# A change to a kernel

A Trainium2 kernel in raw Bass. Each change is traced through the code before it is run; then its result is given, and at the end why.

## The inputs

From the reference program:

~~~python
kernel_name = 'mk_seq_postln_d2_jaxref_r8_ebc5c9'
~~~

The reference program's inputs, by name, type and shape:

~~~text
L0_attn_x: float32 [16, 256, 128]
L0_attn_W_in: float32 [256, 128]
L0_attn_b_in: float32 [256]
L0_attn_conv_w: float32 [256, 1, 4]
L0_attn_conv_b: float32 [256]
L0_attn_W_x: float32 [64, 256]
L0_attn_b_x: float32 [64]
L0_attn_W_dt: float32 [64, 256]
L0_attn_b_dt: float32 [64]
L0_attn_A_log: float32 [64]
L0_attn_D_mat: float32 [64, 256]
L0_attn_W_out: float32 [128, 256]
L0_attn_b_out: float32 [128]
L0_ffn_router_gate: float32 [8, 128]
L0_ffn_w_gate: float32 [8, 512, 128]
L0_ffn_router_up: float32 [8, 128]
L0_ffn_w_up: float32 [8, 512, 128]
L0_ffn_router_down: float32 [8, 512]
L0_ffn_w_down: float32 [8, 128, 512]
L1_attn_ln_gamma: float32 [128]
L1_attn_ln_beta: float32 [128]
L1_attn_W_in: float32 [512, 128]
L1_attn_conv_w: float32 [256, 1, 4]
L1_attn_conv_b: float32 [256]
L1_attn_W_out: float32 [128, 256]
L1_attn_A: float32 [16, 16]
L1_attn_Bm: float32 [16, 256]
L1_attn_Cm: float32 [16, 256]
L1_ffn_Wqkv: float32 [6, 128, 3072]
L1_ffn_q_scale: float32 [6, 64]
L1_ffn_k_scale: float32 [6, 64]
L1_ffn_Wo: float32 [6, 1024, 128]
L1_ffn_ln_g: float32 [6, 128]
L1_ffn_ln_b: float32 [6, 128]
L1_ffn_W1: float32 [6, 128, 682]
L1_ffn_b1: float32 [6, 682]
L1_ffn_W2: float32 [6, 341, 128]
L1_ffn_b2: float32 [6, 128]
~~~

## The kernel

This version passes the check below. Parts that the changes do not touch are left out, as marked.

~~~python
from contextlib import ExitStack
import numpy as np
import concourse.bass as bass
from concourse import mybir
F32 = mybir.dt.float32
BF16 = mybir.dt.bfloat16
I32 = mybir.dt.int32
U32 = mybir.dt.uint32
ALU = mybir.AluOpType
ACT = mybir.ActivationFunctionType
AX = mybir.AxisListType
NSEQ, L, D, P = 16, 256, 128, 128
T = L // P
DI = 256
CI = DI // P
TAPS = 4
S0, S1 = 64, 16
NE, FI = 8, 512
CF = FI // P
DEPTH, HEADS, HD, WIN = 6, 16, 64, 32
NW = L // WIN
NG = 4
KEYS = 2 * WIN
HALF = D // 2
HC = 3
EPS = 1e-5
ROUNDS = 3
RS = 1 + 4 * ROUNDS
VRS = 3 + 3 * ROUNDS
MAGIC = float(0x5F3759DF)
class Steps:
    def __init__(self, ctx, nc, name, steps):
        self.sem = ctx.enter_context(nc.semaphore(name))
        self.index, k = {}, 0
        for s in steps.split():
            s, _, m = s.partition("*")
            k += int(m or 1)
            self.index[s] = k
        self.per = k
    def passed(self, n):
        return n * self.per
    def at(self, step, n, back=0):
        return n * self.per + (self.index[step] - back)
def later(n):
    return not isinstance(n, int) or n > 0
def each_sequence(eng, body):
    body(0)
    with eng.Fori(1, NSEQ) as s:
        body(s)
def at_rest(eng):
    eng.nop(nofuse=True)
def newton_rsqrt(eng, st, n, step, y, var, h, t):
    def own(k):
        count = st.at(step, n, RS - k)
        if not isinstance(count, int) or count > 0:
            eng.wait_ge(st.sem, count)
            at_rest(eng)
# ... lines 58 to 70 left out
    def own(k):
        v.wait_ge(st.sem, st.at(step, n, VRS - k))
# ... lines 73 to 84 left out
def layernorm_stats(v, st, n, src, stats, mv, step_in):
    for t in range(T):
        v.bn_stats(stats[:, t, :], src(t)).then_inc(st.sem, 1)
    v.wait_ge(st.sem, st.at(step_in + "bn", n))
    at_rest(v)
    for t in range(T):
        v.bn_aggr(mv[:, t, :], stats[:, t, :]).then_inc(st.sem, 1)
def rsqrt_seed(v, st, n, pre, var, bits):
    v.tensor_scalar(bits, var, 1, None, ALU.logical_shift_right).then_inc(st.sem, 1)
    v.wait_ge(st.sem, st.at(pre + "sh", n))
    v.tensor_scalar(bits, bits, -1.0, MAGIC, ALU.mult, ALU.add).then_inc(st.sem, 1)
def program(nc, I, out):
    top = ExitStack()
    with top:
        X = top.enter_context(nc.sbuf_tensor("X", [P, NSEQ, T, D], F32))
        ident = top.enter_context(nc.sbuf_tensor("ident", [P, P], F32))
# ... lines 101 to 104 left out
def tools(nc):
    ctx = ExitStack()
    def sb(name, shape, dt=F32):
        return ctx.enter_context(nc.sbuf_tensor(name, shape, dt))
    def ps(name, shape, dt=F32):
        return ctx.enter_context(nc.psum_tensor(name, shape, dt))
    return ctx, sb, ps
def ssm_phase(nc, I, X, ident):
    ctx, sb, ps = tools(nc)
    with ctx:
# ... lines 115 to 152 left out
        loaded = ctx.enter_context(nc.semaphore("a_loaded"))
        xl = ctx.enter_context(nc.semaphore("a_xl"))
        pset = ctx.enter_context(nc.semaphore("a_pset"))
        vset = ctx.enter_context(nc.semaphore("a_vset"))
        aset = ctx.enter_context(nc.semaphore("a_aset"))
        gset = ctx.enter_context(nc.semaphore("a_gset"))
        pe = Steps(ctx, nc, "a_pe", "xt u y")
        va = Steps(ctx, nc, "a_va", "pre rel wx om dbx scan res bn*2 ag*2 ve sh sd out*2")
        aa = Steps(ctx, nc, "a_aa", "xpad abs exp ln dA")
        ga = Steps(ctx, nc, "a_ga", f"stage rs*{RS}")
        LOADS = 11
        block = ctx.enter_context(nc.Block())
        @block.sync
        def _(e):
            for dst, src in [(ident[:, :], I["ident"]), (win[:, :, :], I["a_win"]), (wxd[:, :, :], I["a_wxd"]),
                             (cw[:, :, :], I["a_cw"]), (bias_in[:, :, :], I["a_bias_in"]), (svec[:, :], I["a_svec"]),
                             (dmt[:, :, :], I["a_dmt"]), (wot[:, :, :], I["a_wot"]), (bout[:, :], I["a_bout"]),
                             (ind[:, :], I["ind"]), (ones[:, :], I["ones"])]:
                e.dma_start(dst, src).then_inc(loaded, 16)
            e.dma_start(X[:, :, :, :], I["x"]).then_inc(xl, 16)
# ... lines 173 to 176 left out
            def sequence(s):
                if later(s):
                    e.wait_ge(pe.sem, pe.passed(s))
                at_rest(e)
                e.tensor_copy(xst[:, 0, :], X[:, s, :, :].rearrange("p t d -> p (t d)")).then_inc(ga.sem, 1)
                e.wait_ge(va.sem, va.at("sd", s))
                at_rest(e)
                newton_rsqrt(e, ga, s, "rs", y[:, :], ve[:, :], h[:, :], tt[:, :])
# ... lines 185 to 285 left out
def moe_phase(nc, I, X, ident):
    ctx, sb, ps = tools(nc)
    with ctx:
# ... lines 289 to 323 left out
        loaded = ctx.enter_context(nc.semaphore("b_loaded"))
        route = "mx*{0} ix*{0} xf df sm p0 p1 oh*{0} o2*{0} cb"
        pr_ = Steps(ctx, nc, "b_pe_r", f"xt lg ct*{2 * NE}")
        vr = Steps(ctx, nc, "b_dve_r", "lc " + route.format(2 * T) + f" xc*{T * 2 * NE}")
        ar = Steps(ctx, nc, "b_act_r", f"xT ex ctc*{2 * NE}")
        gr = Steps(ctx, nc, "b_pool_r", "st")
        pm_ = Steps(ctx, nc, "b_pe_m", "g*2 u ld d0 d1")
        vm = Steps(ctx, nc, "b_dve_m", "gu lc " + route.format(T) + f" acc0*{NE} acc1*{NE} bn*2 ag*2 ve nw*{VRS} out*2")
        am_ = Steps(ctx, nc, "b_act_m", "sig*2 ex")
        LOADS = 6
        block = ctx.enter_context(nc.Block())
        def passes(run, eng):
            run((0, 0), None)
            run((1, 1), (0, 0))
            with eng.Fori(0, (NSEQ - 2) // 2) as i:
                for p in range(2):
                    n = 2 * i + (2 + p)
                    run((n, p), (n - 1, 1 - p))
            run(None, (NSEQ - 1, 1))
        @block.sync
        def _(e):
            for dst, src in [(rgu[:, :], I["b_rgu"]), (iota[:, :], I["iota"]), (rd[:, :, :], I["b_rd"]),
                             (wg[:, :, :], I["b_wg"]), (wu[:, :, :], I["b_wu"]), (wd[:, :, :], I["b_wd"])]:
                e.dma_start(dst, src).then_inc(loaded, 16)
        @block.gpsimd
        def _(e):
            def run(R, M):
                if R:
                    n, p = R
                    if not isinstance(n, int) or n >= 2:
                        e.wait_ge(vm.sem, vm.at("acc1", n - 2))
                        at_rest(e)
                    e.tensor_copy(xst[p][:, :], X[:, n, :, :].rearrange("p t d -> p (t d)")).then_inc(gr.sem, 1)
            passes(run, e)
# ... lines 358 to 388 left out
            def run(R, M):
                if R:
                    n, p = R
                    e.wait_ge(pr_.sem, pr_.at("lg", n))
                    e.tensor_copy(lg[:, 0:2 * T, :], pm[1][:, 0:2 * T * NE].rearrange("p (j n) -> p j n", n=NE))\
                        .then_inc(vr.sem, 1)
                    top2(vr, ar, n, 0, 2 * T)
                    for x in range(2 * NE):
                        for t in range(T):
                            j = 2 * t + x // NE
                            e.tensor_scalar(xc[:, t, x, :], xst[p][:, t * D:(t + 1) * D], cb[:, j, x % NE:x % NE + 1],
                                            None, ALU.mult).then_inc(vr.sem, 1)
                if M:
                    m, p = M
                    e.wait_ge(am_.sem, am_.at("sig", m))
                    e.wait_ge(pm_.sem, pm_.at("u", m))
                    e.tensor_tensor(it[:, :, :].rearrange("p c l -> p (c l)"), pu[:, :], sig[:, :], ALU.mult).then_inc(vm.sem, 1)
                    e.wait_ge(pm_.sem, pm_.at("ld", m))
                    e.tensor_copy(lg[:, 2 * T:3 * T, :], pm[1][:, 0:T * NE].rearrange("p (j n) -> p j n", n=NE))\
                        .then_inc(vm.sem, 1)
                    top2(vm, am_, m, 2 * T, 3 * T)
                    for t in range(T):
                        e.wait_ge(pm_.sem, pm_.at(f"d{t}", m))
                        for x in range(NE):
                            if x:
                                e.wait_ge(vm.sem, vm.at(f"acc{t}", m, NE - x))
                            e.scalar_tensor_tensor(acc[:, t, :], pdown[t][:, x * D:(x + 1) * D], cb[:, 2 * T + t, x:x + 1],
                                                   acc[:, t, :] if x else xst[p][:, t * D:(t + 1) * D],
                                                   ALU.mult, ALU.add).then_inc(vm.sem, 1)
                    e.wait_ge(vm.sem, vm.at("acc1", m))
                    layernorm_stats(e, vm, m, lambda t: acc[:, t, :], stats, mv, "")
                    e.wait_ge(vm.sem, vm.at("ag", m))
                    e.tensor_scalar(ve[:, :], mv[:, :, 1], EPS, None, ALU.add).then_inc(vm.sem, 1)
                    vector_rsqrt(e, vm, m, "nw", y[:, :], ve[:, :], h[:, :], tt[:, :])
                    e.wait_ge(vm.sem, vm.at("nw", m))
                    for t in range(T):
                        e.tensor_scalar(X[:, m, t, :], acc[:, t, :], mv[:, t, 0:1], y[:, t:t + 1], ALU.subtract, ALU.mult)\
                            .then_inc(vm.sem, 1)
# ... lines 427 to 429 left out
            def run(R, M):
                if R:
                    n, p = R
                    e.wait_ge(pr_.sem, pr_.at("xt", n))
                    e.activation(xT[:, :], pm[0][:, 0:L], ACT.Copy).then_inc(ar.sem, 1)
                    e.wait_ge(vr.sem, vr.at("df", n))
                    e.activation(ex[:, 0:2 * T], df[:, 0:2 * T], ACT.Exp).then_inc(ar.sem, 1)
                if M:
                    m, q = M
                    for j in range(2):
                        e.wait_ge(pm_.sem, pm_.at("g", m, 1 - j))
                        if j == 0 and later(m):
                            e.wait_ge(vm.sem, vm.at("gu", m - 1))
                        e.activation(sig[:, j * 512:(j + 1) * 512], pg[:, j * 512:(j + 1) * 512], ACT.Silu).then_inc(am_.sem, 1)
                if R:
                    for x in range(2 * NE):
                        e.wait_ge(pr_.sem, pr_.at("ct", n, 2 * NE - 1 - x))
                        e.activation(xcT[p][:, x, :], pm[x % 2][:, 0:L], ACT.Copy).then_inc(ar.sem, 1)
                if M:
                    e.wait_ge(vm.sem, vm.at("df", m))
                    e.activation(ex[:, 2 * T:3 * T], df[:, 2 * T:3 * T], ACT.Exp).then_inc(am_.sem, 1)
            passes(run, e)
        @block.tensor
        def _(e):
            e.wait_ge(loaded, 16 * LOADS)
            def run(R, M):
# ... lines 456 to 464 left out
                def r_lg():
                    if R:
                        n, p = R
                        e.wait_ge(ar.sem, ar.at("xT", n))
                        if not isinstance(n, int) or n >= 2:
                            e.wait_ge(vm.sem, vm.at("lc", n - 2))
                        for t in range(T):
# ... lines 472 to 538 left out
def ssm2_phase(nc, I, X, ident):
    ctx, sb, ps = tools(nc)
    NK = 8
    with ctx:
# ... lines 543 to 563 left out
        y = sb("c_y", [P, 2, T])
        h = sb("c_h", [P, T])
        tt = sb("c_t", [P, T])
        px = ps("c_px", [P, 512])
# ... lines 568 to 572 left out
        loaded = ctx.enter_context(nc.semaphore("c_loaded"))
        vset = ctx.enter_context(nc.semaphore("c_vset"))
        pset = ctx.enter_context(nc.semaphore("c_pset"))
        gset = ctx.enter_context(nc.semaphore("c_gset"))
        pe = Steps(ctx, nc, "c_pe", f"xt v conv z dbl*{NK} k y")
        va = Steps(ctx, nc, "c_va", f"Ibn*2 Iag*2 Ive Ish Isd xh*2 v0 hd*{NK} ad*{NK} kc ky res bn*2 ag*2 ve sh sd out*2"
                   .replace(f"hd*{NK} ad*{NK}", " ".join(f"hd{k} ad{k}" for k in range(NK))))
        aa = Steps(ctx, nc, "c_aa", "xn sg*2 sz")
        ga = Steps(ctx, nc, "c_ga", f"Irs*{RS} rs*{RS}")
        LOADS = 9
        block = ctx.enter_context(nc.Block())
        @block.sync
        def _(e):
            for dst, src in [(winT[:, :], I["c_winT"]), (winu[:, :, :], I["c_winu"]),
                             (cwb[:, :, :], I["c_cw"].to_broadcast([P, TAPS, DI])),
                             (cvb[:, :], I["c_cvb"]), (gb[:, :], I["c_gb"]), (wot[:, :, :], I["c_wot"]),
                             (am[:, 0, :, :], I["c_am"]), (bmT[:, :, :], I["c_bmT"]), (cm[:, :], I["c_cm"])]:
                e.dma_start(dst, src).then_inc(loaded, 16)
# ... lines 591 to 705 left out
def transformer_phase(nc, I, X, ident, out):
    ctx, sb, ps = tools(nc)
    ORDER = [1, 3, 5, 7, 0, 2, 4, 6]
    N = HEADS * HD
    with ctx:
        X0 = sb("X0", [P, NSEQ, T, D])
        wqkv = sb("wqkv", [P, 3 * N])
        wo = sb("wo", [P, N // P, D])
# ... lines 714 to 726 left out
        sq = [sb(f"sq{i}", [P, N]) for i in range(2)]
        n2 = sb("n2", [P, 2, HEADS])
        nh = sb("nh", [P, 2, HEADS])
        nt = sb("nt", [P, 2, HEADS])
        rn = sb("rn", [P, 2, HEADS])
        qk = [sb(f"qk{i}", [P, HEADS, HD]) for i in range(4)]
        m2 = [sb(f"m2_{i}", [P, HEADS, HD]) for i in range(2)]
        rot = [sb(f"rot{i}", [P, N]) for i in range(2)]
        qT = [sb(f"qT{i}", [P, N // P, L]) for i in range(2)]
        kT = [sb(f"kT{i}", [P, N // P, WIN + L]) for i in range(2)]
        V = [sb(f"V{i}", [P, T, 2, N]) for i in range(2)]
        mx = sb("mx", [P, NG, NW])
        sm = sb("sm", [P, NG, NW])
        rc = sb("rc", [P, NG, NW])
        E = [sb(f"E{i}", [P, NW * KEYS]) for i in range(2)]
        PT = [sb(f"PT{i}", [P, NW * KEYS]) for i in range(2)]
        oT = sb("oT", [P, N // P, L])
        yin = sb("yin", [P, L])
        ys = sb("ys", [P, L + 1])
        stats = sb("stats", [P, T, 6])
        mv = sb("mv", [P, T, 2])
        ve = sb("ve", [P, T])
        yr = sb("yr", [P, T])
        yh = sb("yh", [P, T])
        yt = sb("yt", [P, T])
        xh = sb("xh", [P, T, D])
        xnT = sb("xnT", [P, L])
        gl = sb("gl", [P, HC, L])
        hh = sb("hh", [P, HC, L])
        fst = sb("fst", [P, NSEQ * T, 6])
        fmv = sb("fmv", [P, NSEQ * T, 2])
        fv = [sb(f"fv{i}", [P, NSEQ * T]) for i in range(4)]
        pQ = ps("pQ", [P, N])
        pM = [ps("pM0", [P, 512]), ps("pM1", [P, 512])]
        pC = ps("pC", [P, 512])
        pS = ps("pS", [P, NW * KEYS])
        pT = ps("pT", [P, 512])
        pO = ps("pO", [P, 512])
        pOV = [x[:, 0:L].rearrange("p (c t k) -> p c t k", c=2, t=T) for x in (pO, pT)]
        sem = {k: ctx.enter_context(nc.semaphore(k)) for k in
               ("const_loaded", "wqkv_loaded", "wo_loaded", "mlp_loaded", "rows_loaded", "v_setup", "g_setup",
                "tables", "v_shifted", "end_v", "stored")}
        root = Steps(ctx, nc, "end_g", f"rs*{RS}")
        PM = "v0a v0b tr0a tr0b tr1a tr1b v1a v1b tr2a tr2b tr3a tr3b"
        pa = Steps(ctx, nc, "pe_a", "xt qk0 v0a v0b qk1 qk2 qk3 tr0a tr0b tr1a tr1b v1a v1b tr2a tr2b tr3a tr3b")
        sa = Steps(ctx, nc, "act_a", "xs*2 sq0 cp0 v0a v0b sq1 cp1 sq2 cp2 sq3 cp3 tr0a tr0b tr1a tr1b v1a v1b "
                   "tr2a tr2b tr3a tr3b")
        va = Steps(ctx, nc, "dve_a", "rd0 rd1 mn0 r0sh r0sd qn0 qn1 cs0 sn0*2 cs1 sn1*2 rd2 rd3 mn1 r1sh r1sd "
                   "qn2 cs2 sn2*2 qn3 cs3 sn3*2")
        ga = Steps(ctx, nc, "pool_a", f"st rt0*{RS} ad0 ad1 rt1*{RS} ad2 ad3")
        pb = Steps(ctx, nc, "pe_b", "s0 pt0 s1 pv0 pt1 s2 pv1 pt2 s3 pv2 pt3 pv3 wo")
        sb_ = Steps(ctx, nc, "act_b", "ex0 pt0 ex1 ov0*2 pt1 ex2 ov1*2 pt2 ex3 ov2*2 pt3 ov3*2")
        vb = Steps(ctx, nc, "dve_b", " ".join(f"mx{g} su{g} sm{g} rc{g} no{g}" for g in range(4)) + " xa")
        pc = Steps(ctx, nc, "pe_c", "xt back xn h0 h1 h2 w2")
        sc = Steps(ctx, nc, "act_c", "sh*2 xn ge0 ge1 ge2")
        vc = Steps(ctx, nc, "dve_c", "bn*2 ag*2 ve sh sd xh*2 hid0 hid1 hid2 add")
        gc = Steps(ctx, nc, "pool_c", f"st rs*{RS}")
        block = ctx.enter_context(nc.Block())
        layer0 = {}
        def passes(run, eng):
            def one(n, s, l=None, lb=None, lc=None, ln=None):
                s, p = s if isinstance(s, tuple) else (s, s % 2)
                run((n, s, p, l), (n - 1, (s - 1) % NSEQ if isinstance(s, int) else s - 1, 1 - p, lb),
                    (n - 2, (s - 2) % NSEQ if isinstance(s, int) else s - 2, p, lc), (n + 1, None, 1 - p, ln))
            def middle(n0):
                with eng.Fori(0, (NSEQ - 6) // 2) as i:
                    for p in range(2):
                        s = 2 * i + (4 + p)
                        one(s if n0 is None else n0 + s, (s, p))
            layer0["now"] = True
            run(None, None, None, (0, 0, 0, 0))
            run((0, 0, 0, 0), None, None, (1, 1, 1, None))
            run((1, 1, 1, None), (0, 0, 0, 0), None, (2, 2, 0, None))
            one(2, 2, lc=0)
            one(3, 3)
            middle(None)
            one(NSEQ - 2, NSEQ - 2)
            layer0["now"] = False
            with eng.Fori(1, DEPTH) as l:
                n0 = l * NSEQ
                one(n0 - 1, NSEQ - 1, ln=l)
                one(n0, 0, l=l)
                one(n0 + 1, 1, lb=l)
                one(n0 + 2, 2, lc=l)
                one(n0 + 3, 3)
                middle(n0)
                one(n0 + (NSEQ - 2), NSEQ - 2)
            last = DEPTH * NSEQ
            run((last - 1, NSEQ - 1, 1, None), (last - 2, NSEQ - 2, 0, None), (last - 3, NSEQ - 3, 1, None), None)
            run(None, (last - 1, NSEQ - 1, 1, None), (last - 2, NSEQ - 2, 0, None), None)
            run(None, None, (last - 1, NSEQ - 1, 1, None), None)
        @block.sync
        def _(e):
            for dst, src in [(tab[:, :, :, :], I["tab"]), (mask[:, :], I["mask"]), (ones[:, :], I["ones"])]:
                e.dma_start(dst, src).then_inc(sem["const_loaded"], 16)
            def load(l, which):
                if which == "a":
                    e.dma_start(rows[:, :, :], I["rows"][l, :, :, :].to_broadcast([P, 4, HD])).then_inc(sem["rows_loaded"], 16)
                    e.dma_start(wqkv[:, :], I["wqkv"][l, :, :]).then_inc(sem["wqkv_loaded"], 16)
                elif which == "b":
                    e.dma_start(wo[:, :, :], I["wo"][l, :, :, :]).then_inc(sem["wo_loaded"], 16)
                else:
                    e.dma_start(w1[:, :, :], I["w1"][l, :, :, :]).then_inc(sem["mlp_loaded"], 16)
                    e.dma_start(w2[:, :, :], I["w2"][l, :, :, :]).then_inc(sem["mlp_loaded"], 16)
                    e.dma_start(vec[:, :], I["vec"][l, :, :]).then_inc(sem["mlp_loaded"], 16)
                    e.dma_start(b2[:, :], I["b2"][l, :, :]).then_inc(sem["mlp_loaded"], 16)
            def run(A, B, C, nxt):
                if A and A[3] is not None:
                    if later(A[0]):
                        e.wait_ge(sem["tables"], A[3] * 4 * T)
                        e.wait_ge(pa.sem, pa.at("v1b", A[0] - 1))
                    load(A[3], "a")
                if B and B[3] is not None:
                    if later(B[0]):
                        e.wait_ge(pb.sem, pb.at("wo", B[0] - 1))
                    load(B[3], "b")
                if C and C[3] is not None:
                    if later(C[0]):
                        e.wait_ge(pc.sem, pc.at("w2", C[0] - 1))
                    load(C[3], "c")
                if A:
                    n, s, par, l = A
                    if not layer0["now"] or not isinstance(n, int) or n >= 2:
                        e.wait_ge(pb.sem, pb.at("pv3", n - 2))
                    v, w = V[par][:, :, 0, :], V[par][:, :, 1, :]
                    e.wait_ge(sa.sem, sa.at("v0b", n))
                    e.dma_start(w[WIN:P, 0, :], v[0:P - WIN, 0, :]).then_inc(sem["v_shifted"], 16)
                    e.dma_start(w[0:WIN, 1, :], v[P - WIN:P, 0, :]).then_inc(sem["v_shifted"], 16)
                    e.wait_ge(sa.sem, sa.at("v1b", n))
                    e.dma_start(w[WIN:P, 1, :], v[0:P - WIN, 1, :]).then_inc(sem["v_shifted"], 16)
            passes(run, e)
            e.wait_ge(sem["end_v"], 4 + 3 * NSEQ * T)
            e.dma_start(out, X[:, :, :, :]).then_inc(sem["stored"], 16)
            e.wait_ge(sem["stored"], 16)
        @block.gpsimd
        def _(e):
            e.memset(xs[:, 0:WIN + 1], 0.0).then_inc(sem["g_setup"], 1)
            e.memset(ys[:, 0:1], 0.0).then_inc(sem["g_setup"], 1)
            for i in range(2):
                e.memset(kT[i][:, :, 0:WIN], 0.0).then_inc(sem["g_setup"], 1)
                e.memset(V[i][0:WIN, 0, 1, :], 0.0).then_inc(sem["g_setup"], 1)
            def run(A, B, C, nxt):
                if A:
                    n, s, par, l = A
                    if not layer0["now"]:
                        e.wait_ge(vc.sem, vc.at("add", n - NSEQ))
                    if later(n):
                        e.wait_ge(pa.sem, pa.at("xt", n - 1))
                    at_rest(e)
                    e.tensor_copy(xin[:, :], X[:, s, :, :].rearrange("p t d -> p (t d)")).then_inc(ga.sem, 1)
                if C:
                    n, s, par, l = C
                    e.wait_ge(vb.sem, vb.at("xa", n))
                    if later(n):
                        e.wait_ge(pc.sem, pc.at("xt", n - 1))
                    at_rest(e)
                    e.tensor_copy(yin[:, :], X[:, s, :, :].rearrange("p t d -> p (t d)")).then_inc(gc.sem, 1)
                def add(u):
                    if A:
                        n = A[0]
                        e.wait_ge(va.sem, va.at(f"sn{u}", n))
                        at_rest(e)
                        e.tensor_tensor(rot[u % 2][:, :], rot[u % 2][:, :], m2[u % 2][:, :, :].rearrange("p h d -> p (h d)"),
                                        ALU.add).then_inc(ga.sem, 1)
                def roots(t):
                    if A:
                        n = A[0]
                        e.wait_ge(va.sem, va.at(f"r{t}sd", n))
                        at_rest(e)
                        newton_rsqrt(e, ga, n, f"rt{t}", rn[:, :, :], n2[:, :, :], nh[:, :, :], nt[:, :, :])
                roots(0)
                if C:
                    e.wait_ge(vc.sem, vc.at("sd", C[0]))
                    at_rest(e)
                    newton_rsqrt(e, gc, C[0], "rs", yr[:, :], ve[:, :], yh[:, :], yt[:, :])
                add(0)
                add(1)
                roots(1)
                add(2)
                add(3)
            passes(run, e)
            e.wait_ge(sem["end_v"], 4 + 2 * NSEQ * T)
            at_rest(e)
            newton_rsqrt(e, root, 0, "rs", *(fv[i][:, :] for i in (2, 3, 0, 1)))
        @block.vector
        def _(e):
            e.wait_ge(sem["const_loaded"], 48)
            e.tensor_copy(maskb[:, :], mask[:, :]).then_inc(sem["v_setup"], 1)
            e.tensor_copy(identb[:, :], ident[:, :]).then_inc(sem["v_setup"], 1)
            e.tensor_copy(X0[:, :, :, :], X[:, :, :, :]).then_inc(sem["v_setup"], 1)
            e.wait_ge(sem["v_setup"], 3)
            def wide(a, shape):
                return a.to_broadcast(shape)
            def run(A, B, C, nxt):
                if A:
                    n, s, par, l = A
                    if l is not None:
                        e.wait_ge(sem["rows_loaded"], 16 * (l + 1))
                        if later(n):
# ... lines 926 to 931 left out
                def ev(g):
                    return E[g % 2][:, :].rearrange("p (w k) -> p w k", k=KEYS)
                def less_max(g):
                    if B:
                        b = B[0]
                        e.wait_ge(pb.sem, pb.at(f"s{g}", b))
                        e.tensor_reduce(mx[:, g, :], sv, AX.X, ALU.max).then_inc(vb.sem, 1)
                        e.wait_ge(vb.sem, vb.at(f"mx{g}", b))
                        e.tensor_tensor(ev(g), sv, wide(mx[:, g, :].unsqueeze(2), [P, NW, KEYS]), ALU.subtract).then_inc(vb.sem, 1)
                def by_sum(g):
                    if B:
                        b = B[0]
                        e.wait_ge(sb_.sem, sb_.at(f"ex{g}", b))
                        e.tensor_reduce(sm[:, g, :], ev(g), AX.X, ALU.add).then_inc(vb.sem, 1)
                        e.wait_ge(vb.sem, vb.at(f"sm{g}", b))
                        e.reciprocal(rc[:, g, :], sm[:, g, :]).then_inc(vb.sem, 1)
                        e.wait_ge(vb.sem, vb.at(f"rc{g}", b))
                        e.tensor_tensor(ev(g), ev(g), wide(rc[:, g, :].unsqueeze(2), [P, NW, KEYS]), ALU.mult).then_inc(vb.sem, 1)
                def norm2(u, A=A):
                    if A:
                        n = A[0]
                        e.wait_ge(sa.sem, sa.at(f"sq{u}", n))
                        e.tensor_reduce(n2[:, u % 2, :], sq[u % 2][:, :].rearrange("p (h d) -> p h d", d=HD), AX.X, ALU.add)\
                            .then_inc(va.sem, 1)
                def roots(t):
                    if A:
                        n = A[0]
                        e.wait_ge(va.sem, va.at(f"rd{2 * t + 1}", n))
                        e.tensor_scalar(n2[:, :, :], n2[:, :, :], 1e-24, None, ALU.max).then_inc(va.sem, 1)
                        e.wait_ge(va.sem, va.at(f"mn{t}", n))
                        rsqrt_seed(e, va, n, f"r{t}", n2[:, :, :].bitcast(I32), rn[:, :, :].bitcast(I32))
                def unit(u):
                    if A:
                        n = A[0]
                        e.wait_ge(sa.sem, sa.at(f"cp{u}", n))
                        e.wait_ge(ga.sem, ga.at(f"rt{u // 2}", n))
                        e.tensor_tensor(qk[u][:, :, :], qk[u][:, :, :],
                                        wide(rn[:, u % 2, :].unsqueeze(2), [P, HEADS, HD]), ALU.mult).then_inc(va.sem, 1)
                def rotate(u):
                    if A:
                        n = A[0]
                        t, w = u // 2, u % 2
                        e.wait_ge(va.sem, va.at(f"qn{u}", n))
                        if u >= 2:
                            e.wait_ge(pa.sem, pa.at(f"tr{u - 2}b", n))
                        elif later(n):
                            e.wait_ge(pa.sem, pa.at(f"tr{u + 2}b", n - 1))
                        e.tensor_tensor(rot[u % 2][:, :].rearrange("p (h d) -> p h d", d=HD), qk[u][:, :, :],
                                        wide(tabl[:, t, 2 * w, :].unsqueeze(1), [P, HEADS, HD]), ALU.mult).then_inc(va.sem, 1)
                        for a, b_ in ((0, HD // 2), (HD // 2, 0)):
                            e.tensor_tensor(m2[u % 2][:, :, a:a + HD // 2], qk[u][:, :, b_:b_ + HD // 2],
                                            wide(tabl[:, t, 2 * w + 1, a:a + HD // 2].unsqueeze(1), [P, HEADS, HD // 2]),
                                            ALU.mult).then_inc(va.sem, 1)
                def hid(j):
                    if C:
                        e.wait_ge(sc.sem, sc.at(f"ge{j}", C[0]))
                        e.scalar_tensor_tensor(hh[:, j, :], pC[:, 0:L], vec[:, 2 + j:3 + j], gl[:, j, :], ALU.add, ALU.mult)\
                            .then_inc(vc.sem, 1)
                def stats_c():
                    if C:
                        c = C[0]
                        e.wait_ge(pc.sem, pc.at("back", c))
                        layernorm_stats(e, vc, c, lambda t: pC[:, L + t * P:L + (t + 1) * P], stats, mv, "")
                        e.wait_ge(vc.sem, vc.at("ag", c))
                        e.tensor_scalar(ve[:, :], mv[:, :, 1], EPS, None, ALU.add).then_inc(vc.sem, 1)
                        e.wait_ge(vc.sem, vc.at("ve", c))
                        rsqrt_seed(e, vc, c, "", ve[:, :].bitcast(I32), yr[:, :].bitcast(I32))
                def normal_c():
                    if C:
                        e.wait_ge(gc.sem, gc.at("rs", C[0]))
                        for t in range(T):
                            e.tensor_scalar(xh[:, t, :], pC[:, L + t * P:L + (t + 1) * P], mv[:, t, 0:1], yr[:, t:t + 1],
                                            ALU.subtract, ALU.mult).then_inc(vc.sem, 1)
                less_max(0)
                by_sum(0)
                norm2(1)
                less_max(1)
                roots(0)
                by_sum(1)
                stats_c()
                unit(0)
                unit(1)
                rotate(0)
                less_max(2)
                normal_c()
                rotate(1)
                by_sum(2)
                norm2(2)
                norm2(3)
                roots(1)
                less_max(3)
                by_sum(3)
                hid(0)
                unit(2)
                rotate(2)
                hid(1)
                unit(3)
                rotate(3)
                hid(2)
                if C:
                    e.wait_ge(pc.sem, pc.at("w2", C[0]))
                    xv = X[:, C[1], :, :].rearrange("p t d -> p (t d)")
                    e.tensor_tensor(xv, xv, pC[:, 0:L], ALU.add).then_inc(vc.sem, 1)
                norm2(0, nxt)
                if B:
                    e.wait_ge(pb.sem, pb.at("wo", B[0]))
                    xv = X[:, B[1], :, :].rearrange("p t d -> p (t d)")
                    e.tensor_tensor(xv, xv, pT[:, 0:L], ALU.add).then_inc(vb.sem, 1)
            passes(run, e)
            ev = sem["end_v"]
            NT = NSEQ * T
            e.wait_ge(vc.sem, vc.at("add", DEPTH * NSEQ - 1))
            e.tensor_tensor(X0[:, :, :, :], X0[:, :, :, :], X[:, :, :, :], ALU.add).then_inc(ev, 1)
            e.wait_ge(ev, 1)
            xf = X0[:, :, :, :].rearrange("p s t d -> p (s t) d")
            for t in range(NT):
                e.bn_stats(fst[:, t, :], xf[:, t, :]).then_inc(ev, 1)
            e.wait_ge(ev, 1 + NT)
            for t in range(NT):
                e.bn_aggr(fmv[:, t, :], fst[:, t, :]).then_inc(ev, 1)
            e.wait_ge(ev, 1 + 2 * NT)
            e.tensor_scalar(fv[3][:, :], fmv[:, :, 1], EPS, None, ALU.add).then_inc(ev, 1)
            e.wait_ge(ev, 2 + 2 * NT)
            e.tensor_scalar(fv[2][:, :].bitcast(I32), fv[3][:, :].bitcast(I32), 1, None, ALU.logical_shift_right).then_inc(ev, 1)
            e.wait_ge(ev, 3 + 2 * NT)
            e.tensor_scalar(fv[2][:, :].bitcast(I32), fv[2][:, :].bitcast(I32), -1.0, MAGIC, ALU.mult, ALU.add).then_inc(ev, 1)
            e.wait_ge(root.sem, RS)
            xo = X[:, :, :, :].rearrange("p s t d -> p (s t) d")
            for t in range(NT):
                e.tensor_scalar(xo[:, t, :], xf[:, t, :], fmv[:, t, 0:1], fv[2][:, t:t + 1], ALU.subtract, ALU.mult).then_inc(ev, 1)
        @block.scalar
        def _(e):
            e.wait_ge(sem["g_setup"], 6)
            def run(A, B, C, nxt):
                def copy_m(kind, u):
                    if A:
                        n, s, par, l = A
                        for i, half in enumerate("ab"):
                            if kind == "v" and i == 0 and u == 0 and (not layer0["now"] or not isinstance(n, int) or n >= 2):
                                e.wait_ge(sem["v_shifted"], 48 * (n - 1))
                                e.wait_ge(pb.sem, pb.at("pv3", n - 2))
                            e.wait_ge(pa.sem, pa.at(f"{kind}{u}{half}", n))
                            if kind == "v":
                                dst, src = V[par][:, u, 0, i * 512:(i + 1) * 512], pM[i][:, :]
                            else:
                                t, w = u // 2, u % 2
                                buf, off = (kT[par], WIN) if w else (qT[par], 0)
                                dst = buf[:, 4 * i:4 * i + 4, off + t * P:off + (t + 1) * P]
                                src = pM[i][:, :].rearrange("p (c t) -> p c t", c=4)
                            e.activation(dst, src, ACT.Copy).then_inc(sa.sem, 1)
                def squares(u, A=A):
                    if A:
                        n = A[0]
                        e.wait_ge(pa.sem, pa.at(f"qk{u}", n))
                        if u >= 2:
                            e.wait_ge(va.sem, va.at(f"rd{u - 2}", n))
                        elif later(n):
                            e.wait_ge(va.sem, va.at(f"rd{u + 2}", n - 1))
                        e.activation(sq[u % 2][:, :], pQ[:, :], ACT.Square).then_inc(sa.sem, 1)
                        if later(n):
                            e.wait_ge(va.sem, va.at(f"sn{u}", n - 1))
                        e.activation(qk[u][:, :, :].rearrange("p h d -> p (h d)"), pQ[:, :], ACT.Copy).then_inc(sa.sem, 1)
                def exps(g):
                    if B:
                        e.wait_ge(vb.sem, vb.at(f"su{g}", B[0]))
                        e.activation(E[g % 2][:, :], E[g % 2][:, :], ACT.Exp, scale=8.0).then_inc(sb_.sem, 1)
                def copy_b(g):
                    if B:
                        e.wait_ge(pb.sem, pb.at(f"pt{g}", B[0]))
                        e.activation(PT[g % 2][:, :], pT[:, :], ACT.Copy).then_inc(sb_.sem, 1)
                def copy_o(g):
                    if B:
                        e.wait_ge(pb.sem, pb.at(f"pv{g}", B[0]))
                        for i in range(2):
                            e.activation(oT[:, 2 * g:2 * g + 2, :].rearrange("p c (t k) -> p c t k", t=T)[:, :, :, KEYS * i:KEYS * (i + 1)],
                                         pOV[i], ACT.Copy).then_inc(sb_.sem, 1)
                def gelu(j):
                    if C:
                        e.wait_ge(pc.sem, pc.at(f"h{j}", C[0]))
                        e.activation(gl[:, j, :], pC[:, L:2 * L], ACT.Gelu, bias=vec[:, 2 + HC + j:3 + HC + j]).then_inc(sc.sem, 1)
                exps(0)
                copy_m("v", 0)
                if C:
                    e.wait_ge(pc.sem, pc.at("xt", C[0]))
                    e.activation(ys[0:HALF, 0:L], pC[0:HALF, 0:L], ACT.Copy).then_inc(sc.sem, 1)
                    e.activation(ys[HALF:P, 1:L + 1], pC[HALF:P, 0:L], ACT.Copy).then_inc(sc.sem, 1)
                squares(1)
                copy_b(0)
                exps(1)
                squares(2)
                copy_o(0)
                copy_b(1)
                exps(2)
                squares(3)
                copy_o(1)
                copy_m("tr", 0)
                if C:
                    if C[3] is not None:
                        e.wait_ge(sem["mlp_loaded"], 64 * (C[3] + 1))
                    e.wait_ge(pc.sem, pc.at("xn", C[0]))
                    e.activation(xnT[:, :], pC[:, 0:L], ACT.Identity, bias=vec[:, 1:2], scale=vec[:, 0:1]).then_inc(sc.sem, 1)
                copy_b(2)
                exps(3)
                copy_m("tr", 1)
                gelu(0)
                copy_m("v", 1)
                copy_o(2)
                gelu(1)
                copy_m("tr", 2)
                copy_b(3)
                gelu(2)
                copy_o(3)
                copy_m("tr", 3)
                if nxt:
                    e.wait_ge(pa.sem, pa.at("xt", nxt[0]))
                    e.activation(xs[0:HALF, WIN:WIN + L], pM[0][0:HALF, 0:L], ACT.Copy).then_inc(sa.sem, 1)
                    e.activation(xs[HALF:P, WIN + 1:WIN + L + 1], pM[0][HALF:P, 0:L], ACT.Copy).then_inc(sa.sem, 1)
                squares(0, nxt)
            passes(run, e)
        @block.tensor
        def _(e):
            e.wait_ge(sem["v_setup"], 3)
            e.wait_ge(sem["g_setup"], 6)
            before = {}
            prev = ["tr3a", "tr3b"]
            for name in ["xt"] + PM.split():
                i = 0 if name == "xt" or name[-1] == "a" else 1
                before[name] = prev[i]
                prev[i] = "xs" if name == "xt" else name
            def run(A, B, C, nxt):
                def bank_free(n, name):
                    back = before[name]
                    first = name == "xt" or name == "v0b"
                    if not first:
                        e.wait_ge(sa.sem, sa.at(back, n))
                    elif later(n):
                        e.wait_ge(sa.sem, sa.at(back, n - 1))
                def a_xt(A):
                    if not A:
                        return
                    n, s, par, l = A
                    e.wait_ge(ga.sem, ga.at("st", n))
                    bank_free(n, "xt")
                    for t in range(T):
                        m = e.transpose(pM[0][:, t * P:(t + 1) * P], xin[:, t * P:(t + 1) * P], ident[:, :])
                    m.then_inc(pa.sem, 1)
                def a_qk(u, A=A):
                    if not A:
                        return
                    n, s, par, l = A
                    t, w = u // 2, u % 2
                    if u == 0:
                        if l is not None:
                            e.wait_ge(sem["wqkv_loaded"], 16 * (l + 1))
                        e.wait_ge(sa.sem, sa.at("xs", n))
                    if u:
                        e.wait_ge(sa.sem, sa.at(f"cp{u - 1}", n))
                    for i in range(2):
                        m = e.matmul(pQ[:, i * 512:(i + 1) * 512], xs[:, WIN + t * P:WIN + (t + 1) * P],
                                     wqkv[:, w * N + i * 512:w * N + (i + 1) * 512], start=True, stop=True)
                    m.then_inc(pa.sem, 1)
                def a_v(u):
                    if not A:
                        return
                    n, s, par, l = A
                    o = WIN + u * P
                    for i, half in enumerate("ab"):
                        bank_free(n, f"v{u}{half}")
                        e.matmul(pM[i][:, :], xs[:, o:o + P], wqkv[:, 2 * N + i * 512:2 * N + (i + 1) * 512],
                                 start=True, stop=True).then_inc(pa.sem, 1)
                def a_tr(u):
                    if not A:
                        return
                    n, s, par, l = A
                    e.wait_ge(ga.sem, ga.at(f"ad{u}", n))
                    for i, half in enumerate("ab"):
                        bank_free(n, f"tr{u}{half}")
                        for c in range(4):
                            m = e.transpose(pM[i][:, c * P:(c + 1) * P], rot[u % 2][:, (4 * i + c) * P:(4 * i + c + 1) * P], ident[:, :])
                        m.then_inc(pa.sem, 1)
                def b_s(g):
                    if not B:
                        return
                    b, s, par, l = B
                    if g == 0:
                        e.wait_ge(sa.sem, sa.at("tr3b", b))
                        e.wait_ge(sem["v_shifted"], 48 * (b + 1))
                    if g or later(b):
                        e.wait_ge(vb.sem, vb.at(f"su{g - 1}", b) if g else vb.at("su3", b - 1))
                    e.matmul(pS[:, :], identb[:, :], maskb[:, :], start=True, stop=False, skip_group_check=True)
                    for i, w in enumerate(ORDER):
                        for j in range(4):
                            h = 4 * g + j
                            r = HD * (h % 2)
                            m = e.matmul(pS[32 * j:32 * j + 32, i * KEYS:(i + 1) * KEYS], qT[par][r:r + HD, h // 2, WIN * w:WIN * (w + 1)],
                                         kT[par][r:r + HD, h // 2, WIN * w:WIN * (w + 2)], start=False, stop=(i == NW - 1),
                                         skip_group_check=True, tile_position=(r, 32 * j))
                    m.then_inc(pb.sem, 1)
                def b_pt(g):
                    if not B:
                        return
                    b = B[0]
                    e.wait_ge(vb.sem, vb.at(f"no{g}", b))
                    if g:
                        e.wait_ge(sb_.sem, sb_.at(f"ov{g - 1}", b))
                    elif later(b):
                        e.wait_ge(vb.sem, vb.at("xa", b - 1))
                    for i in range(4):
                        m = e.transpose(pT[:, i * P:(i + 1) * P], E[g % 2][:, i * P:(i + 1) * P], ident[:, :])
                    m.then_inc(pb.sem, 1)
                def b_pv(g):
                    if not B:
                        return
                    b, s, par, l = B
                    e.wait_ge(sb_.sem, sb_.at(f"pt{g}", b))
                    at_rest(e)
                    for i, w in enumerate(ORDER):
                        r = KEYS * (i % 2)
                        for j in range(4):
                            h = 4 * g + j
                            c = HD * (j % 2)
                            m = e.matmul(pOV[i % 2][c:c + HD, j // 2, w // 4, WIN * (w % 2):WIN * (w % 2 + 1)], V[par][r:r + KEYS, w // 4, 1 - w % 2, h * HD:(h + 1) * HD],
                                         PT[g % 2][r:r + KEYS, (i // 2) * P + 32 * j:(i // 2) * P + 32 * j + 32],
                                         start=True, stop=True, tile_position=(r, c))
                    m.then_inc(pb.sem, 1)
                def b_wo():
                    if not B:
                        return
                    b, s, par, l = B
                    if l is not None:
                        e.wait_ge(sem["wo_loaded"], 16 * (l + 1))
                    e.wait_ge(sb_.sem, sb_.at("ov3", b))
                    for t in range(T):
                        for c in range(N // P):
                            m = e.matmul(pT[:, t * P:(t + 1) * P], oT[:, c, t * P:(t + 1) * P], wo[:, c, :], start=c == 0, stop=c == N // P - 1)
                    m.then_inc(pb.sem, 1)
                def c_xt():
                    if not C:
                        return
                    c, s, par, l = C
                    e.wait_ge(gc.sem, gc.at("st", c))
                    if later(c):
                        e.wait_ge(vc.sem, vc.at("add", c - 1))
                    for t in range(T):
                        m = e.transpose(pC[:, t * P:(t + 1) * P], yin[:, t * P:(t + 1) * P], ident[:, :])
                    m.then_inc(pc.sem, 1)
                def c_back():
                    if not C:
                        return
                    c = C[0]
                    e.wait_ge(sc.sem, sc.at("sh", c))
                    for t in range(T):
                        m = e.transpose(pC[:, L + t * P:L + (t + 1) * P], ys[:, t * P:(t + 1) * P], ident[:, :])
                    m.then_inc(pc.sem, 1)
                def c_xn():
                    if not C:
                        return
                    c = C[0]
                    e.wait_ge(vc.sem, vc.at("xh", c))
                    for t in range(T):
                        m = e.transpose(pC[:, t * P:(t + 1) * P], xh[:, t, :], ident[:, :])
                    m.then_inc(pc.sem, 1)
                def c_h(j):
                    if not C:
                        return
                    c, s, par, l = C
                    if j == 0:
                        if l is not None:
                            e.wait_ge(sem["mlp_loaded"], 64 * (l + 1))
                        e.wait_ge(sc.sem, sc.at("xn", c))
                    else:
                        e.wait_ge(vc.sem, vc.at(f"hid{j - 1}", c))
                    e.matmul(pC[:, 0:L], w1[:, j, :], xnT[:, :], start=True, stop=True)
                    e.matmul(pC[:, L:2 * L], w1[:, HC + j, :], xnT[:, :], start=True, stop=True).then_inc(pc.sem, 1)
                def c_w2():
                    if not C:
                        return
                    c = C[0]
                    e.wait_ge(vc.sem, vc.at("hid2", c))
                    for t in range(T):
                        for j in range(HC):
                            e.matmul(pC[:, t * P:(t + 1) * P], hh[:, j, t * P:(t + 1) * P], w2[:, j, :], start=j == 0, stop=False)
                        m = e.matmul(pC[:, t * P:(t + 1) * P], ones[:, :], b2[:, :], start=False, stop=True)
                    m.then_inc(pc.sem, 1)
                b_s(0)
                a_v(0)
                c_xt()
                a_qk(1)
                c_back()
                b_pt(0)
                b_s(1)
                a_qk(2)
                b_pv(0)
                a_qk(3)
                b_pt(1)
                b_s(2)
                b_pv(1)
                a_tr(0)
                c_xn()
                b_pt(2)
                b_s(3)
                a_tr(1)
                c_h(0)
                b_pv(2)
                a_v(1)
                b_pt(3)
                c_h(1)
                a_tr(2)
                b_pv(3)
                c_h(2)
                a_tr(3)
                a_xt(nxt)
                c_w2()
                a_qk(0, nxt)
                b_wo()
            passes(run, e)
def layout(i):
    f = np.float32
    def rows(a, inner=P):
        return a.reshape(a.shape[0] // inner, inner, *a.shape[1:]).swapaxes(0, 1)
    a = {}
    g = lambda k: np.asarray(i[k])
    a["x"] = g("L0_attn_x").reshape(NSEQ, T, P, D).transpose(2, 0, 1, 3)
    a["a_win"] = rows(g("L0_attn_W_in"))
    a["a_wxd"] = rows(np.concatenate([g("L0_attn_W_dt").T, g("L0_attn_W_x").T], 1))
    a["a_cw"] = rows(g("L0_attn_conv_w")[:, 0, :])
    a["a_bias_in"] = rows(np.stack([g("L0_attn_b_in"), g("L0_attn_conv_b")], 1))
    a["a_svec"] = np.stack([g("L0_attn_b_dt"), g("L0_attn_b_x"), g("L0_attn_A_log")], 1)
    a["a_dmt"] = rows(g("L0_attn_D_mat").T)
    a["a_wot"] = rows(g("L0_attn_W_out").T)
    a["a_bout"] = g("L0_attn_b_out")[None]
    a["b_wg"] = g("L0_ffn_w_gate").transpose(2, 0, 1)
    a["b_wu"] = g("L0_ffn_w_up").transpose(2, 0, 1)
    a["b_wd"] = rows(g("L0_ffn_w_down").transpose(2, 0, 1).reshape(FI, NE * D))
    a["b_rgu"] = np.concatenate([g("L0_ffn_router_gate").T, g("L0_ffn_router_up").T], 1)
    a["b_rd"] = rows(g("L0_ffn_router_down").T)
    a["c_winT"] = g("L1_attn_W_in").T
    a["c_winu"] = rows(g("L1_attn_W_in")[0:DI])
    a["c_cw"] = g("L1_attn_conv_w")[:, 0, :].T[None]
    a["c_cvb"] = g("L1_attn_conv_b").reshape(CI, P).T
    a["c_gb"] = np.stack([g("L1_attn_ln_gamma"), g("L1_attn_ln_beta")], 1)
    a["c_wot"] = rows(g("L1_attn_W_out").T)
    a["c_am"] = np.stack([g("L1_attn_A"), g("L1_attn_A").T], 1)
    a["c_bmT"] = rows(g("L1_attn_Bm").T)
    a["c_cm"] = g("L1_attn_Cm")
    a["wqkv"] = g("L1_ffn_Wqkv")
    a["wo"] = g("L1_ffn_Wo").reshape(DEPTH, HEADS * HD // P, P, D).transpose(0, 2, 1, 3)
    m = g("L1_ffn_W2").shape[1]
    w1 = np.zeros((DEPTH, D, 2, HC * P), f)
    w1[:, :, :, :m] = g("L1_ffn_W1").reshape(DEPTH, D, 2, m)
    a["w1"] = w1.reshape(DEPTH, D, 2 * HC, P)
    w2 = np.zeros((DEPTH, HC * P, D), f)
    w2[:, :m] = g("L1_ffn_W2")
    a["w2"] = w2.reshape(DEPTH, HC, P, D).transpose(0, 2, 1, 3)
    b1 = np.zeros((DEPTH, 2, HC * P), f)
    b1[:, :, :m] = g("L1_ffn_b1").reshape(DEPTH, 2, m)
    a["vec"] = np.concatenate([np.stack([g("L1_ffn_ln_g"), g("L1_ffn_ln_b")], 2),
                               b1.reshape(DEPTH, 2 * HC, P).transpose(0, 2, 1)], 2)
    a["b2"] = g("L1_ffn_b2")[:, None]
    q, k = g("L1_ffn_q_scale"), g("L1_ffn_k_scale")
    swap = lambda v: np.concatenate([v[:, HD // 2:], v[:, :HD // 2]], 1)
    a["rows"] = np.stack([q, swap(q), k, swap(k)], 1)[:, None]
    a["ident"] = np.eye(P, dtype=f)
    a["ones"] = np.ones((1, P), f)
    a["iota"] = np.tile(np.arange(NE, dtype=f), (P, 1))
# ... lines 1397 to 1412 left out
    a["mask"] = np.tile(mask.reshape(WIN, NW * KEYS), (4, 1)).astype(f)
    return {k: np.ascontiguousarray(v) for k, v in a.items()}
def kernel(**inputs):
# ... lines 1416 to 1419 left out
    I = {k: nc.dram_tensor("in_" + k, v.shape, mybir.dt.from_np(v.dtype), kind="ExternalInput").ap() for k, v in arrays.items()}
    out = nc.dram_tensor("out", (P, NSEQ, T, D), F32, kind="ExternalOutput").ap()
    program(nc, I, out)
    r = _run(nc, [{"in_" + k: v for k, v in arrays.items()}], core_ids=[0])
    return r.results[0]["out"].transpose(1, 2, 0, 3).reshape(NSEQ, L, D)
~~~

## The check

Each version is built for the chip and then run in the instruction-level simulator with its race detector on. The run must end, and the outputs must be finite and agree with the reference within bounds. A version can fail by a data race, a semaphore race, a deadlock, NaN or inf, wrong values, a read of memory that it has not written, or a refusal by the build. The simulator fills memory that was never written with NaN and refuses most reads of bytes that still belong to an earlier tile.

## Change 1, to the kernel above

~~~diff
--- before.py
+++ after.py
@@ -771,7 +771,7 @@
         pa = Steps(ctx, nc, "pe_a", "xt qk0 v0a v0b qk1 qk2 qk3 tr0a tr0b tr1a tr1b v1a v1b tr2a tr2b tr3a tr3b")
         sa = Steps(ctx, nc, "act_a", "xs*2 sq0 cp0 v0a v0b sq1 cp1 sq2 cp2 sq3 cp3 tr0a tr0b tr1a tr1b v1a v1b "
                    "tr2a tr2b tr3a tr3b")
-        va = Steps(ctx, nc, "dve_a", "rd0 rd1 mn0 r0sh r0sd qn0 qn1 cs0 sn0*2 cs1 sn1*2 rd2 rd3 mn1 r1sh r1sd "
+        va = Steps(ctx, nc, "dve_a", "rd0 rd1 mn0 r0sh r0sd qn0 cs0 sn0*2 qn1 cs1 sn1*2 rd2 rd3 mn1 r1sh r1sd "
                    "qn2 cs2 sn2*2 qn3 cs3 sn3*2")
         ga = Steps(ctx, nc, "pool_a", f"st rt0*{RS} ad0 ad1 rt1*{RS} ad2 ad3")
         pb = Steps(ctx, nc, "pe_b", "s0 pt0 s1 pv0 pt1 s2 pv1 pt2 s3 pv2 pt3 pv3 wo")
@@ -868,8 +868,6 @@
             def run(A, B, C, nxt):
                 if A:
                     n, s, par, l = A
-                    if not layer0["now"]:
-                        e.wait_ge(vc.sem, vc.at("add", n - NSEQ))
                     if later(n):
                         e.wait_ge(pa.sem, pa.at("xt", n - 1))
                     at_rest(e)
@@ -1010,12 +1008,12 @@
                 by_sum(1)
                 stats_c()
                 unit(0)
-                unit(1)
                 rotate(0)
                 less_max(2)
                 normal_c()
+                by_sum(2)
+                unit(1)
                 rotate(1)
-                by_sum(2)
                 norm2(2)
                 norm2(3)
                 roots(1)
@@ -1026,17 +1024,17 @@
                 rotate(2)
                 hid(1)
                 unit(3)
+                hid(2)
                 rotate(3)
-                hid(2)
                 if C:
                     e.wait_ge(pc.sem, pc.at("w2", C[0]))
                     xv = X[:, C[1], :, :].rearrange("p t d -> p (t d)")
                     e.tensor_tensor(xv, xv, pC[:, 0:L], ALU.add).then_inc(vc.sem, 1)
-                norm2(0, nxt)
                 if B:
                     e.wait_ge(pb.sem, pb.at("wo", B[0]))
                     xv = X[:, B[1], :, :].rearrange("p t d -> p (t d)")
                     e.tensor_tensor(xv, xv, pT[:, 0:L], ALU.add).then_inc(vb.sem, 1)
+                norm2(0, nxt)
             passes(run, e)
             ev = sem["end_v"]
             NT = NSEQ * T
@@ -1120,9 +1118,9 @@
                 exps(1)
                 squares(2)
                 copy_o(0)
+                squares(3)
                 copy_b(1)
                 exps(2)
-                squares(3)
                 copy_o(1)
                 copy_m("tr", 0)
                 if C:
@@ -1131,16 +1129,16 @@
                     e.wait_ge(pc.sem, pc.at("xn", C[0]))
                     e.activation(xnT[:, :], pC[:, 0:L], ACT.Identity, bias=vec[:, 1:2], scale=vec[:, 0:1]).then_inc(sc.sem, 1)
                 copy_b(2)
+                copy_o(2)
+                copy_m("tr", 1)
                 exps(3)
-                copy_m("tr", 1)
                 gelu(0)
                 copy_m("v", 1)
-                copy_o(2)
+                copy_b(3)
                 gelu(1)
+                copy_o(3)
+                gelu(2)
                 copy_m("tr", 2)
-                copy_b(3)
-                gelu(2)
-                copy_o(3)
                 copy_m("tr", 3)
                 if nxt:
                     e.wait_ge(pa.sem, pa.at("xt", nxt[0]))
@@ -1330,20 +1328,20 @@
                 c_xn()
                 b_pt(2)
                 b_s(3)
+                b_pv(2)
+                c_h(0)
                 a_tr(1)
-                c_h(0)
-                b_pv(2)
                 a_v(1)
                 b_pt(3)
                 c_h(1)
-                a_tr(2)
                 b_pv(3)
                 c_h(2)
+                a_tr(2)
+                c_w2()
+                b_wo()
                 a_tr(3)
                 a_xt(nxt)
-                c_w2()
                 a_qk(0, nxt)
-                b_wo()
             passes(run, e)
 def layout(i):
     f = np.float32
~~~

### Trace

1. Hunks in order.
 - `va`: the step string becomes "qn0 cs0 sn0*2 qn1 cs1 sn1*2" (DVE semaphore `dve_a`).
 - Pool: the `vc "add"` wait before the `xin` copy of `X[:, s]` is removed.
 - DVE: `unit(1)` moves after `by_sum(2)` and just before `rotate(1)`; `hid(2)` goes before `rotate(3)`; `norm2(0, nxt)` goes after the `xa` add.
 - ACT: `squares(3)` goes before `copy_b(1)`; `copy_o(2)` and `copy_m("tr", 1)` go before `exps(3)`; `copy_b(3)`, `copy_o(3)` and `gelu(2)` go before `copy_m("tr", 2)`. Touches `act_a`, `act_b`, `E`, `PT`, `oT`.
 - PE: `b_pv(2)` goes before `c_h(0)` and `a_tr(1)`; `a_tr(2)` follows `c_h(2)`; `c_w2` and `b_wo` come before `a_tr(3)`. Touches pT, pO, pC, pM.

2. Does `va` match the new DVE order? `unit(u)` adds 1 (qn) and `rotate(u)` adds 1+2 (cs, sn). The calls now run unit0, rotate0, unit1, rotate1, giving qn0, cs0, sn0*2, qn1, cs1, sn1*2. The later part rd2, rd3, mn1, r1sh, r1sd, qn2... is unchanged. `norm2(0, nxt)` still issues rd0 first for the next n. The counts agree.

3. Can Pool read `X[:, s]` before the previous layer's add? At pass n with A in layer 1, one pass earlier Pool ran C = n-3 and executed `e.wait_ge(vc.sem, vc.at("sd", C[0]))`. The counter `vc.sem` rises only on DVE, in order, and sd of n-3 lies well above add of n-16. With n = 16, sd of 13 is far above add of 0. That retained wait covers the removed one.

4. `vb` and `vc` orders. DVE emits mx/su/sm/rc/no for g = 0, 1, 2, 3 and then xa; bn, ag, ve, sh, sd, xh, hid0..2, add. Both match their strings.

5. PE counters. `pb`: s0 pt0 s1 pv0 pt1 s2 pv1 pt2 s3 pv2 pt3 pv3 wo, matching. `pa`: tr0, tr1, v1, tr2, tr3, then xt and qk0 of the next n, matching. `pc`: xn, h0, h1, h2, w2, matching.

6. ACT counter `sa`: sq1 cp1 sq2 cp2 sq3 cp3 tr0 tr1 v1 tr2 tr3, matching. `sc`: sh, xn, ge0..2, matching.

7. ACT counter `sb_`: does its string, which the diff leaves alone, match the new order? The string is "ex0 pt0 ex1 ov0*2 pt1 ex2 ov1*2 pt2 ex3 ov2*2 pt3 ov3*2", so pt2 = 10, ex3 = 11, ov2 = 13, pt3 = 14 and per = 16. The new issue order after `copy_b(2)` is `copy_o(2)` (counts 11 and 12), `copy_m("tr", 1)`, then `exps(3)` (count 13). So ex3 really lands at 13 while `sb_.at("ex3", 0)` is 11.

8. Who waits on ex3? DVE's `by_sum(3)`: `e.wait_ge(sb_.sem, sb_.at(f"ex{g}", b))`, then `e.tensor_reduce(sm[:, g, :], ev(g), ...)` on E[1]. For b = 0 the wait passes at 11, after the first half of `copy_o(2)`. For a middle b = 40 it is 651, and `exps(3)` makes 653; the last, b = 95, behaves alike.

9. Does something else hold `by_sum(3)` behind `exps(3)`? Before it on DVE is only `less_max(3)`, whose su3 increment is what releases `exps(3)`: `e.wait_ge(vb.sem, vb.at(f"su{g}", B[0]))`. So both engines are freed on E[1] by the same subtract. ACT reads and writes E[1] in place while DVE reduces it, and then `no3` multiplies it in place. The chip overview in the Trainium skill says engines run independently and order only through semaphores. Nothing orders the two.

10. Is that point reached without a hang, in the first B pass (A = 1, B = 0)? squares3 needs qk3, issued after pv0 and cp2: available. copy_b1 needs no1; exps2 needs su2, which needs s2: available. pt2 needs no2, now before `unit(1)`. pv2 needs pt2, then `copy_o(2)` runs. a_tr1 needs ad1, from sn1 after `by_sum(2)`: available. `less_max(3)` needs s3, issued earlier. No cycle.

11. The other `sb_` waits: ov2 at 13 is met after `exps(3)`, which is stricter and safe; pt3 = 14 and ov3 = 16 are correct. Afterwards hid0, c_h1, gelu1, hid1, c_h2, gelu2, hid2, c_w2 resolve in order. `b_wo` waits ov3 before overwriting pT.

12. Some lines of `run` and `newton_rsqrt` are left out; none printed as calling between `less_max(3)` and `by_sum(3)` changes step 9.

13. Forecast: the unordered exp against the reduce and multiply on E[1] arises on every B pass, first at sequence 0, before any output could be compared. Wrong softmax values would follow, but the race detector should report the data race first.

Verdict before the run: it fails with a data race (chance of passing: 3 in 100).

### Result

The version failed with a data race.

~~~text
RaceCondition: Single-core race (core 0)
READ(E1) without proper synchronization with prior op WRITE(E1) which is DVE instruction #2661, but this READ is only synchronized with DVE instructions through #2660.
Prior Instruction I-7166 : DVE TensorTensor wait:S[dve_b]>=16 out=[dt.float32@E1_set:[[512, 128], [1, 512]]] in=[dt.float32@pS_set:[[512, 128], [1, 512]], dt.float32@mx_set+24:[[32, 128], [1, 8], [0, 64]]] op=AluOpType.subtract  update:S[dve_b]++1
Current Instruction I-7168 : DVE TensorReduce wait:S[act_b]>=11 out=[dt.float32@sm_set+24:[[32, 128], [1, 8]]] in=[dt.float32@E1_set:[[512, 128], [64, 8], [1, 64]]] op=AluOpType.add axis=AxisListType.X  update:S[dve_b]++1
~~~

## Trying a fix

Steps 7 to 9 found it: I-7168 is `by_sum(3)` at the stale ex3 count, `act_b` >= 11, and I-7166 is the su3 subtract into E1. The `sb_` string must place ov2 before ex3, matching ACT's order, so ex3 becomes 13.

~~~diff
--- before.py
+++ after.py
@@ -776,5 +776,5 @@
         ga = Steps(ctx, nc, "pool_a", f"st rt0*{RS} ad0 ad1 rt1*{RS} ad2 ad3")
         pb = Steps(ctx, nc, "pe_b", "s0 pt0 s1 pv0 pt1 s2 pv1 pt2 s3 pv2 pt3 pv3 wo")
-        sb_ = Steps(ctx, nc, "act_b", "ex0 pt0 ex1 ov0*2 pt1 ex2 ov1*2 pt2 ex3 ov2*2 pt3 ov3*2")
+        sb_ = Steps(ctx, nc, "act_b", "ex0 pt0 ex1 ov0*2 pt1 ex2 ov1*2 pt2 ov2*2 ex3 pt3 ov3*2")
         vb = Steps(ctx, nc, "dve_b", " ".join(f"mx{g} su{g} sm{g} rc{g} no{g}" for g in range(4)) + " xa")
         pc = Steps(ctx, nc, "pe_c", "xt back xn h0 h1 h2 w2")
~~~

With ov2 at 12 and ex3 at 13, `by_sum(3)` starts only after `exps(3)`, which itself waits for su3. `b_pt(3)` now waits for 12 instead of 13, exactly the end of `copy_o(2)`, and no3 still places it after the exponential. The period stays 16, and pt3 and ov3 keep their counts. No new wait cycle appears in the printed order; a second hidden fault in the other moves is the remaining risk. Chance of passing: 93 in 100.

The patched version passed the check.

The pass confirms that the corrected count orders the accesses to E[1] in the simulator; the patched version was not run on a chip. The patch cures the fault and undoes none of the change's moves. "Steps 7 to 9 found it" is too broad: the stale wait is there, but step 9 follows another pair than the printed one. The removed Pool wait was not tested alone.

## Why change 1 failed

A step string only names counts; the order in which the engine issues its increments decides what a wait covers. Before the change the ex3 wait also ordered DVE's reduce after DVE's own subtract, by way of ACT. Program order on DVE does not replace that: the Trainium skill's VectorE page says the DRAIN does not make a same-engine read-after-write safe. A chip would be harmed (not run): the reduce may also sum values before the exponential.

The trace in hindsight. The verdict was right. Steps 7 and 8 decided it and hold: ex3 is requested at 11 and delivered at 13. Step 9 is false in "both engines are freed on E[1] by the same subtract": of the two only `exps(3)` waits for su3, count 17 at b = 0, while the reduce waits for an `act_b` count that no longer depends on the subtract. The reported pair is accordingly DVE's own subtract and reduce, where steps 9 and 13 followed ACT's exponential against the reduce and the multiply; by the code those are unordered too, but they are not what was printed. The counts 651 and 653 for b = 40 recount correctly. No second fault appeared: the patched version's pass agrees, in the simulator, with step 3 on the removed Pool wait and with step 10 on the absence of a cycle.

To carry over. When instructions are reordered on an engine whose semaphore counts come from a step string, recount that string against the new issue order, and for each shifted wait ask which earlier accesses, the waiter's own engine's included, it had been ordering.
